# A change to a kernel

A Trainium2 kernel in raw Bass. Each change is traced through the code before it is run; then its result is given, and at the end why.

## The inputs

From the reference program:

~~~python
kernel_name = 'mk_decoder_preln_d1_seqx_r4_77c778'
~~~

The reference program's inputs, by name, type and shape:

~~~text
x: float32 [2, 1024, 256]
ctx_1024: float32 [2, 154, 256]
L0_attn_Wq: float32 [256, 256]
L0_attn_bq: float32 [256]
L0_attn_Wk: float32 [256, 256]
L0_attn_bk: float32 [256]
L0_attn_Wv: float32 [256, 256]
L0_attn_bv: float32 [256]
L0_xattn_g1: float32 [256]
L0_xattn_b1: float32 [256]
L0_xattn_g2: float32 [256]
L0_xattn_b2: float32 [256]
L0_xattn_Wq: float32 [256, 512]
L0_xattn_Wkv: float32 [256, 1024]
L0_xattn_Wout: float32 [512, 256]
L0_xattn_bout: float32 [256]
L0_ffn_Wr: float32 [256, 8]
L0_ffn_br: float32 [8]
L0_ffn_W1: float32 [8, 256, 256]
L0_ffn_b1: float32 [8, 256]
L0_ffn_W2: float32 [8, 256, 256]
L0_ffn_b2: float32 [8, 256]
~~~

## The kernel

This version passes the check below. Parts that the changes do not touch are left out, as marked.

~~~python
from contextlib import ExitStack
import concourse.bass as bass
from concourse import mybir
ALU = mybir.AluOpType
ACT = mybir.ActivationFunctionType
AX = mybir.AxisListType.X
F32 = mybir.dt.float32
F32R = mybir.dt.float32r
BF16 = mybir.dt.bfloat16
I32 = mybir.dt.int32
P = 128
B, S, D = 2, 1024, 256
M = 154
CT = 77
H, DH = 8, 64
E = 8
KB = D // P
TB = S // P
T = B * TB
N = B * S
# ... lines 21 to 24 left out
NBLK = H + H // HG
HM = H * M
REC = D + 4
# ... lines 28 to 32 left out
def at(off, n):
    return slice(off, off + n) if isinstance(off, int) else bass.ds(off, n)
def batch_of(t):
    return t // TB if isinstance(t, int) else (t >> 3).with_bounds(min_val=0, max_val=B - 1)
def known_zero(t):
    return isinstance(t, int) and t == 0
def build(nc, x, ctx_in, Wq, bq, Wk, bk, Wv, bv, g1, b1, g2, b2, WqX, Wkv, Wout, bout, Wr, br, W1, fb1, W2, fb2, out):
    X = x.rearrange("b (t p) d -> p (b t) d", p=P)
    OUT = out.rearrange("b s d -> (b s) d")
    slots = nc.dram_tensor("slots", [N, REC], F32)
# ... lines 43 to 45 left out
    with ExitStack() as whole:
        def sem(ctx, name):
            return ctx.enter_context(nc.semaphore(name))
        slab = whole.enter_context(nc.sbuf_tensor("slab", [P, SLAB], mybir.dt.uint8))
        origin = nc.sbuf_base - SLAB
        def lay(start, things):
            made = []
            for name, shape, dt in things:
                n = sizes[dt]
                for k in shape[1:]:
                    n *= k
                start = (start + 31) // 32 * 32
                made.append(nc.alloc_sbuf_tensor_at(name, shape, dt, offset=origin + start))
                start += n
            assert start <= SLAB, (start, SLAB)
            return made, start
        ps = whole.enter_context(nc.psum_tensor("ps", [P, 8, 512], F32))
        (ident, tri, ones, mhalf, tokens, cb, u, Ah, Al), end = lay(0, [
            ("ident", [P, P], F32), ("tri", [P, P], BF16), ("ones", [P, P], BF16), ("mhalf", [P, 4], F32),
            ("tokens", [P, T], I32),
            ("cb", [P, KB], F32),
            ("u", [P, T], F32),
            ("Ah", [P, KB, D], F32R), ("Al", [P, KB, D], F32R)])
        KW_AT = end = (end + 31) // 32 * 32
        (KWh, KWl), end = lay(end, [(f"KW{s}", [P, B * KB * HM], F32R) for s in "hl"])
        VW_AT = end
        (VWh, VWl), end = lay(end, [(f"VW{s}", [P, B * NBLK * D], F32R) for s in "hl"])
        XR_AT = end
        (xr,), end = lay(end, [("xr", [P, T * D], F32)])
        XT_AT = end
        (xhTh, xhTl), end = lay(end, [(f"xhT{s}", [P, B * KB * S], F32R) for s in "hl"])
        V_AT = end
        (Vh, Vl), TEMP = lay(end, [(f"V{s}", [P, T * D], F32R) for s in "hl"])
# ... lines 79 to 84 stand in the diff
        assert end <= VW_AT
        (wqx, wqTh, wqTl, wo, bqb, bkb, wqbk, prod), end = lay(VW_AT, [
            ("wqx", [P, KB, H * DH], F32), ("wqTh", [P, 4, D], F32R), ("wqTl", [P, 4, D], F32R), ("wo", [P, 4, D], F32),
            ("bqb", [P, D], F32), ("bkb", [P, D], F32), ("wqbk", [P, KB], F32), ("prod", [P, 5, D], F32)])
        assert end <= XR_AT
        (wv,), end = lay(V_AT + 14 * ROW, [("wv", [P, KB, D], F32)])
        assert end <= V_AT + T * ROW
        (wqr, wkr, aqh, akh, aql, akl), end = lay(V_AT + (T + 4) * ROW, [
            ("wqr", [P, KB, D], F32), ("wkr", [P, KB, D], F32), ("aqTh", [P, KB, D], F32R), ("akTh", [P, KB, D], F32R),
            ("aqTl", [P, KB, D], F32R), ("akTl", [P, KB, D], F32R)])
        assert end <= TEMP
        (kTh, kTl, vTh, vTl, vremh, vreml, woh, wol, wvh, wvl, xh, bvb, init, g2c, cst, cmv, crs, xst, xmv, xnm, xrs, qk), _ = lay(TEMP, [
# ... lines 97 to 103 left out
        with ExitStack() as ph:
# ... lines 105 to 108 left out
            Q = {n: sem(ph, "a_" + n) for n in names}
            x_in = [sem(ph, f"x_in{c}") for c in range(4)]
# ... lines 111 to 126 left out
            def pieces(q):
# ... lines 128 to 140 left out
                if kind == "kw":
                    _, k, h = q
# ... lines 143 to 155 left out
            def _(sp):
                wkv_in = Wkv.rearrange("(k p) e -> p k e", p=P)
                sp.dma_start(ctx_n[:], ctx_in.rearrange("b (a p) d -> p (b a) d", p=CT)).then_inc(Q["ctx_ld"], 16)
                sp.dma_start(xr3[:, 0:4, :], X[:, 0:4, :]).then_inc(x_in[0], 16)
                sp.dma_start(wqr[:], Wq.rearrange("(k p) e -> p k e", p=P)).then_inc(Q["wq_ld"], 16)
                sp.dma_start(wkr[:], Wk.rearrange("(k p) e -> p k e", p=P)).then_inc(Q["wk_ld"], 16)
                sp.dma_start(bqb[:], row(bq).broadcast_to([P, D])).then_inc(Q["bias_ld"], 16)
                sp.dma_start(bkb[:], row(bk).broadcast_to([P, D])).then_inc(Q["bias_ld"], 16)
                sp.dma_start(wv[:], Wv.rearrange("(k p) e -> p k e", p=P)).then_inc(Q["wv_ld"], 16)
                sp.dma_start(g2c[:, 0:KB], g2.rearrange("(k p) -> p k", p=P), allow_slow_non_contiguous=True).then_inc(Q["g2_ld"], 16)
                sp.dma_start(g2c[:, KB:2 * KB], b2.rearrange("(k p) -> p k", p=P), allow_slow_non_contiguous=True).then_inc(Q["g2_ld"], 16)
                sp.dma_start(wkv[:, :, keys], wkv_in[:, :, keys]).then_inc(Q["wk2_ld"], 16)
                sp.dma_start(wqx[:], WqX.rearrange("(k p) e -> p k e", p=P)).then_inc(Q["wqx_ld"], 16)
                sp.dma_start(wkv[:, :, values], wkv_in[:, :, values]).then_inc(Q["wv2_ld"], 16)
                sp.dma_start(xr3[:, 4:8, :], X[:, 4:8, :]).then_inc(x_in[1], 16)
                sp.dma_start(wo[:], Wout.rearrange("(j p) d -> p j d", p=P)).then_inc(Q["wo_ld"], 16)
                for c in range(2, 4):
                    sp.dma_start(xr3[:, 4 * c:4 * c + 4, :], X[:, 4 * c:4 * c + 4, :]).then_inc(x_in[c], 16)
                sp.dma_start(bvb[:], row(bv).broadcast_to([P, D])).then_inc(Q["bv_ld"], 16)
                sp.wait_ge(Q["init_done"], 2)
                for k in range(N // P):
                    sp.dma_start(slots[k * P:(k + 1) * P, :], init[:]).then_inc(slots_set, 16)
                sp.wait_ge(slots_set, 16 * (N // P))
            @block.gpsimd
            def _(pool):
# ... lines 181 to 212 left out
                def add_bv(c):
# ... lines 214 to 217 left out
                    g.tensor_tensor(xc, xc, bvb[:].rearrange("p (a d) -> p a d", a=1).broadcast_to([P, 4, D]), ALU.add).then_inc(Q["bv_done"], 1)
                for t in range(T):
# ... lines 220 to 229 left out
                    if t == 5:
# ... lines 231 to 233 left out
                        g.iota(init[:, REC - 1:REC].bitcast(I32), pattern=[[0, 1]], base=int(FAR), channel_multiplier=0).then_inc(Q["init_done"], 1)
                        g.iota(tokens[:], pattern=[[P, T]], base=0, channel_multiplier=1).then_inc(Q["iota_done"], 1)
# ... lines 236 to 239 left out
                    g.tensor_scalar(xh[:, t % 2, :], xr3[:, t, :], xnm[:, t:t + 1], xrs[:, t:t + 1], ALU.add, ALU.mult).then_inc(Q["xh_done"], 1)
# ... lines 241 to 244 left out
            def _(act):
                a = nc.scalar.activation
                def split_high(n):
                    ld, hi, raw = splits[n][:3]
                    act.wait_ge(Q[ld], 16)
                    a(hi, raw, ACT.Copy).then_inc(Q["split_hi"], 1)
                for q in items:
# ... lines 252 to 256 left out
                    if q == ("kv", 0):
                        split_high(2)
                        act.wait_ge(Q["dots_done"], 5)
                        for k in range(KB):
                            a(wvh[:, k, D:D + 2], wqbk[:, k:k + 1].broadcast_to([P, 2]), ACT.Copy).then_inc(Q["wcol_hi"], 1)
                    if q == ("T", 3):
                        split_high(3)
                    if kind == "T":
# ... lines 265 to 267 left out
                        a(dst, ps[:, t % 2, 0:D].rearrange("p (k n) -> p k n", k=KB), ACT.Copy).then_inc(Q["xt_hi"], 1)
                    elif kind == "V":
                        act.wait_ge(Q["v_mm"], t + 1)
                        a(Vh[:, t * D:(t + 1) * D], ps[:, 2 + t % 2, 0:D], ACT.Copy).then_inc(Q["v_hi"], 1)
                    else:
                        act.wait_ge(Q["unit_mm"], number[q] + 1)
                        if kind == "cn":
                            act.wait_ge(Q["g2_ld"], 32)
                            a(cnf[:, t, :], ps[:, 4 + number[q] % 4, 0:B * M], ACT.Identity, bias=g2c[:, KB + t:KB + t + 1],
                              scale=g2c[:, t:t + 1]).then_inc(Q["cn_aff"], 1)
                            act.wait_ge(Q["cn_aff"], t + 1)
                        src, hi, lo = pieces(q)
                        a(hi, src, ACT.Copy).then_inc(Q["unit_hi"], 1)
            @block.vector
            def _(dve):
                v = nc.vector
                def x_stats(tiles):
                    for t in tiles:
# ... lines 286 to 289 left out
                        if t % 4 == 3:
# ... lines 291 to 295 left out
                            v.tensor_scalar(xnm[:, 4 * c:t + 1], xmv[:, 4 * c:t + 1, 0], -1.0, None, ALU.mult).then_inc(Q["xvar"], 1)
# ... lines 297 to 312 left out
                for a in range(4):
                    v.tensor_scalar(ctx_n[:, a, :], ctx_n[:, a, :], cmv[:, a, 0:1], crs[:, a:a + 1],
                                    ALU.subtract, ALU.mult).then_inc(Q["cz"], 1)
                dve.wait_ge(Q["bias_ld"], 32)
                for n, (w, bias, to) in enumerate(((wqr[:, 0, :], bkb, wqbk[:, 0:1]), (wqr[:, 1, :], bkb, wqbk[:, 1:2]),
                                                   (wkr[:, 0, :], bqb, cb[:, 0:1]), (wkr[:, 1, :], bqb, cb[:, 1:2]),
                                                   (bqb[:], bkb, qk[:]))):
                    v.tensor_tensor_reduce(prod[:, n, :], w, bias[:], 1.0, 0.0, ALU.mult, ALU.add, to).then_inc(Q["dots_done"], 1)
# ... lines 321 to 349 left out
            def _(pe):
                def product(o, a, b, first=True, last=True):
                    nc.tensor.matmul(o, a[0], b[0], start=first, stop=False)
                    nc.tensor.matmul(o, a[0], b[1], start=False, stop=False)
                    return nc.tensor.matmul(o, a[1], b[0], start=False, stop=last)
                def unit(q):
# ... lines 356 to 392 left out
                    elif kind == "kw":
                        _, k, h = q
# ... lines 395 to 397 left out
                    elif kind == "vw":
                        _, b, j = q
# ... lines 400 to 436 left out
        PSC = D ** -0.5
        P2SC = DH ** -0.5
        with ExitStack() as ph:
            (GTh, GTl, Pr, PTh, PTl, P2, P2r, P2Th, P2Tl, x1s, x2s, rec, zn, xnTh, xnTl, z3, z3T, g1b, b1b, boutb, wr, brb, desc, base, sm, racc, oh, idx), _ = lay(TEMP, [
# ... lines 441 to 460 left out
                ("wr", [P, KB, E], F32),
                ("brb", [P, E], F32),
                ("desc", [P, E], F32),
                ("base", [P, E], F32),
                ("sm", [P, 160], F32),
                ("racc", [P, E], BF16),
                ("oh", [P, E], BF16),
                ("idx", [P, 1], I32)])
# ... lines 469 to 475 stand in the diff
            names = ("par_ld const_c g_mm g_hi g_lo s_mm s_max s_sh s_nb p_done rs_done tp_mm tp_hi tp_lo pv_mm "
                     "x1_done st1_done mv1_done v1_done r1_done z_done zg_done zn_done xb_done zt_mm xn_hi xn_lo "
                     "sim_mm max2 nb2_done exp2 rs2_done p2_done t2_mm t2_hi t2_lo out_mm x2_done st3_done mv3_done "
                     "v3_done r3_done z3_done zt3_mm zt3_sb lg_mm lg_done mx3_done nmx3_done e8_done w8_done wm_done "
                     "oh_done gate_done rg_done cnt_mm far_done pb_done q1_done q2_done slot_done idx_done racc_done "
                     "x2_out scattered idx_read token_set rec_x").split()
            Q = {n: sem(ph, n) for n in names}
            holes = [KW_AT, KW_AT + 4 * B * KB * HM, VW_AT, VW_AT + 4 * B * NBLK * D,
                     XT_AT, XT_AT + 4 * B * KB * S, V_AT, V_AT + 4 * T * D]
            W = {}
            for half in range(2):
                for n in range(2):
                    for part in range(3):
                        hole = holes[4 * half + 2 * n + min(part, 1)]
                        name, dt = f"W{n + 1}{('hi', 'lo', 'raw')[part]}{half}", (F32R, F32R, F32)[part]
                        (W[n, part, half],), _ = lay(hole, [(name, [P, E // 2, KB * D], dt)])
# ... lines 492 to 498 stand in the diff
                shares[s_] = (range(done, done + n_pool), range(done + n_pool, done + n_pool + n_dve))
                done += n_pool + n_dve
            assert done == len(order)
# ... lines 502 to 507 stand in the diff
                return (P2Thz, P2Tlz) if isinstance(t, int) and t == T - 1 else (P2Th, P2Tl)
            def piece(i, part):
                e, n = order[i]
                return W[n, part, e // (E // 2)][:, e % (E // 2), :]
            block = ph.enter_context(nc.Block())
            BIG = ps[:].rearrange("p b n -> p (b n)")
            def bank(i):
# ... lines 515 to 522 stand in the diff
                    slot(s, s % 2)
                with eng.Fori(*LOOP, 2) as s:
                    slot(s, 1)
                    slot(s + 1, 0)
                slot(LOOP[1], 1)
            def pairs(t):
                return t // 2 + 1 if isinstance(t, int) else (t >> 1) + 1
            def live(t):
                return not isinstance(t, int) or 0 <= t < T
            @block.sync
            def _(sp):
                sp.dma_start(g1b[:], row(g1).broadcast_to([P, D])).then_inc(Q["par_ld"], 16)
                sp.dma_start(b1b[:], row(b1).broadcast_to([P, D])).then_inc(Q["par_ld"], 16)
                sp.dma_start(boutb[:], row(bout).broadcast_to([P, D])).then_inc(Q["par_ld"], 16)
                sp.dma_start(wr[:], Wr.rearrange("(k p) e -> p k e", p=P)).then_inc(Q["par_ld"], 16)
# ... lines 538 to 552 stand in the diff
                def mm(o, a, b, first=False, last=False):
                    return nc.tensor.matmul(o, a, b, start=first, stop=last)
                def product(o, a, b, first=True, last=True):
                    mm(o, a[0], b[0], first)
                    mm(o, a[0], b[1])
                    return mm(o, a[1], b[0], False, last)
                def project(t):
                    if not isinstance(t, int) or t >= 2:
                        pe.wait_ge(Q["tp_lo"], 2 * (t - 1))
                    t_even = t if isinstance(t, int) else t.with_bounds(min_val=LOOP[0] + 1, max_val=T - 2)
                    for k in range(KB):
                        for d in range(KB):
                            o = at(batch_of(t) * ((KB - 1) * S) + d * S + t_even * P, 2 * P)
                            last = product(bank(4)[:, k * 2 * P:(k + 1) * 2 * P], (Ah[:, d, k * P:(k + 1) * P], Al[:, d, k * P:(k + 1) * P]),
                                           (xhTh[:, o], xhTl[:, o]), d == 0, d == KB - 1)
                    last.then_inc(Q["g_mm"], 1)
                def p_turn(t):
                    pe.wait_ge(Q["p_done"], t + 1)
                    if isinstance(t, int) and t + 1 >= T:
# ... lines 572 to 574 left out
                    if not isinstance(t, int) or t >= 3:
                        pe.wait_ge(Q["x2_done"], t - 2)
                    for n in range(TB):
                        last = nc.tensor.transpose(BIG[:, (3 * 4 + n) * P:(3 * 4 + n + 1) * P], Pr[:, n * P:(n + 1) * P], ident[:])
# ... lines 579 to 588 stand in the diff
                            h = (n - H) * HG
                            src = p2_of(t)[1][:, h:h + HG, :].rearrange("p h m -> p (h m)")
                            rows = RK
                        last = nc.tensor.transpose(BIG[0:rows, n * P:(n + 1) * P], src, ident[:])
                        if n % 4 == 3 or n == NBLK - 1:
                            last.then_inc(Q["t2_mm"], 1)
                def sim(t):
                    pe.wait_ge(Q["xn_lo"], t + 1)
                    b = batch_of(t)
                    for g in range(3):
                        if g == 2 and (not isinstance(t, int) or t >= 3):
# ... lines 600 to 608 left out
                def z3_turn(t):
# ... lines 610 to 612 left out
                    pe.wait_ge(Q["tp_lo"], 2 * T if isinstance(t, int) and t + 4 > T else 2 * (t + 4))
# ... lines 614 to 628 left out
                def logits(t):
                    if known_zero(t):
                        pe.wait_ge(Q["par_ld"], 80)
                    pe.wait_ge(Q["zt3_sb"], t + 1)
                    for k in range(KB):
                        last = mm(bank(4)[:, 0:E], z3T[:, k * P:(k + 1) * P], wr[:, k, :], k == 0, k == KB - 1)
                    last.then_inc(Q["lg_mm"], 1)
                def scores(t, odd):
                    pe.wait_ge(Q["g_lo"], pairs(t))
                    if not isinstance(t, int) or t >= 3:
                        pe.wait_ge(Q["t2_lo"], 3 * (t - 2) if not isinstance(t, int) or t - 2 <= T else 3 * T)
                    b = batch_of(t)
                    c = slice(odd * P, (odd + 1) * P)
# ... lines 642 to 648 stand in the diff
                    pe.wait_ge(Q["exp2"], 3 * T if isinstance(sim_tile, int) and sim_tile >= T else 3 * sim_tile + 3)
                    mm(bank(7)[:, 0:E], tri[:], oh[:], True, False)
                    mm(bank(7)[:, 0:E], ones[:], racc[:], False, True).then_inc(Q["cnt_mm"], 1)
                def outp(t, blocks):
# ... lines 653 to 655 left out
                    for n in blocks:
                        if n == 0:
                            pe.wait_ge(Q["tp_lo"], 2 * T if isinstance(t, int) and t + 3 > T else 2 * (t + 3))
                        if n % 4 == 0:
                            pe.wait_ge(Q["t2_lo"], 3 * t + n // 4 + 1)
                        rows = P if n < H else RK
# ... lines 662 to 667 left out
                def z_turn(t):
                    pe.wait_ge(Q["zn_done"], t + 1)
                    if not known_zero(t):
                        pe.wait_ge(Q["exp2"], 3 * (t - 1) + 1)
                    for k in range(KB):
                        d = slice(k * P, (k + 1) * P)
                        last = nc.tensor.transpose(bank(5)[:, d], zn[:, d], ident[:])
                    last.then_inc(Q["zt_mm"], 1)
                def slot(s, odd):
# ... lines 677 to 681 left out
                        sim(s - 2)
                    if live(s - 4):
                        z3_turn(s - 4)
                    if live(s - 1):
# ... lines 686 to 692 stand in the diff
                        count(s - 4, s - 2)
                    if live(s - 1):
                        z_turn(s - 1)
                    if odd and live(s + 1):
# ... lines 697 to 703 left out
                slots_of(pe, slot)
                p_turn(T - 1)
                p2_turn(T - 3)
                sim(T - 2)
# ... lines 708 to 715 stand in the diff
                z3_turn(T - 3)
                logits(T - 3)
                count(T - 3, T - 1)
                p2_turn(T - 1)
# ... lines 720 to 728 left out
            def _(act):
                a = nc.scalar.activation
                def p_hi(t):
                    for h in range(2):
                        act.wait_ge(Q["tp_mm"], 2 * t + h + 1)
                        a(PTh[:, h * 512:(h + 1) * 512], bank(3 + h), ACT.Copy).then_inc(Q["tp_hi"], 1)
                def p2_hi(t):
                    for g in range(3):
                        act.wait_ge(Q["t2_mm"], 3 * t + g + 1)
                        rows, n = (P, 512) if g < 2 else (RK, 256)
                        a(p2t_of(t)[0][0:rows, g * 512:g * 512 + n], bank(g)[0:rows, 0:n], ACT.Copy).then_inc(Q["t2_hi"], 1)
                def exp2(t):
                    for g in range(3):
                        act.wait_ge(Q["nb2_done"], 3 * t + g + 1)
                        for n in range(*SIMG[g]):
                            o = (n - SIMG[g][0]) * M
                            last = a(p2_of(t)[0][:, n * M:(n + 1) * M], bank(5 + g)[:, o:o + M], ACT.Exp, bias=nb2[:, n:n + 1], scale=P2SC,
# ... lines 746 to 756 stand in the diff
                        act.wait_ge(Q["gate_done"], t)
                    a(e8, lg, ACT.Exp, bias=nmx3, scale=1.0, accum_out=se).then_inc(Q["e8_done"], 1)
                def exps(t):
                    act.wait_ge(Q["s_nb"], t + 1)
# ... lines 761 to 767 stand in the diff
                def g_hi(t):
                    act.wait_ge(Q["g_mm"], pairs(t))
                    for k in range(KB):
                        last = a(GTh[:, k, :], bank(4)[:, k * 2 * P:(k + 1) * 2 * P], ACT.Identity, bias=cb[:, k:k + 1], scale=1.0)
                    last.then_inc(Q["g_hi"], 1)
                def weights_hi(s):
                    for share in shares[s]:
                        for i in share:
                            e, n = order[i]
                            act.wait_ge(w_ld[n, e // (E // 2)], 16)
                            a(piece(i, 0), piece(i, 2), ACT.Copy).then_inc(w_hi, 1)
                def slot(s, odd):
# ... lines 780 to 789 left out
                    if live(s - 1):
                        xn_hi(s - 1)
                    if odd and live(s + 1):
# ... lines 793 to 805 stand in the diff
                record(T - 3)
                gate(T - 3)
                weights_hi(T + 1)
                p2_hi(T - 1)
                record(T - 2)
                weights_hi(T + 2)
# ... lines 812 to 815 left out
            def _(pool):
                g = nc.gpsimd
                g.memset(racc[:], 0.0).then_inc(Q["const_c"], 1)
                g.iota(q8, pattern=[[1, E]], base=0, channel_multiplier=0, allow_small_or_imprecise_dtypes=True).then_inc(Q["const_c"], 1)
                pool.wait_ge(Q["const_c"], 2)
                g.tensor_scalar(desc[:], q8, -1.0, float(E), ALU.mult, ALU.add).then_inc(Q["const_c"], 1)
                g.tensor_scalar(base[:], q8, float(CAP), 0.0, ALU.mult, ALU.add).then_inc(Q["const_c"], 1)
                last_row = pool.to_reg(N - 1)
                pool.wait_ge(Q["par_ld"], 80)
                def affine(t):
# ... lines 826 to 828 left out
                    g.tensor_tensor(zn[:], zn[:], g1b[:], ALU.mult).then_inc(Q["zg_done"], 1)
                    pool.wait_ge(Q["zg_done"], t + 1)
                    g.tensor_tensor(zn[:], zn[:], b1b[:], ALU.add).then_inc(Q["zn_done"], 1)
                def residual(t):
                    g.tensor_tensor(xr[:, at(t * D, D)], x1s[:], boutb[:], ALU.add).then_inc(Q["xb_done"], 1)
                def norm(t):
                    pool.wait_ge(Q["rs2_done"], t + 1)
# ... lines 836 to 849 stand in the diff
                    g.tensor_tensor(r3_of(t), v3, mhalf[:, 0:1], ALU.pow).then_inc(Q["r3_done"], 1)
                def weights_lo(s):
                    for i in shares[s][0]:
                        pool.wait_ge(w_hi, i + 1)
                        g.tensor_tensor(piece(i, 1), piece(i, 2), piece(i, 0).bitcast(F32), ALU.subtract).then_inc(w_pool, 1)
                def slot(s, odd):
# ... lines 856 to 883 left out
            def _(dve):
                v = nc.vector
                def p_lo(t):
# ... lines 887 to 890 left out
                    v.reciprocal(rs, ssum).then_inc(Q["rs_done"], 1)
                def x2_p2lo(t, p):
                    def p2_lo(g):
                        if live(p):
                            dve.wait_ge(Q["t2_hi"], 3 * p + g + 1)
                            rows, n = (P, 512) if g < 2 else (RK, 256)
                            c = slice(g * 512, g * 512 + n)
                            p2h, p2l = p2t_of(p)
                            v.tensor_tensor(p2l[0:rows, c], bank(g)[0:rows, 0:n], p2h[0:rows, c].bitcast(F32), ALU.subtract).then_inc(Q["t2_lo"], 1)
                    if live(t):
                        dve.wait_ge(Q["out_mm"], t + 1)
                        dve.wait_ge(Q["xb_done"], t + 1)
                        if not known_zero(t):
                            dve.wait_ge(Q["rec_x"], t)
                            dve.wait_ge(Q["z3_done"], t)
                        v.tensor_tensor(x2s[:, 0:D], out_bank(t)[:, 0:D], xr[:, at(t * D, D)], ALU.add).then_inc(Q["x2_done"], 1)
                        dve.wait_ge(Q["x2_done"], t + 1)
                        dve.nop(nofuse=True)
                        v.bn_stats(st3, x2s[:, 0:D]).then_inc(Q["st3_done"], 1)
                    p2_lo(0)
                    if live(t):
                        dve.wait_ge(Q["st3_done"], t + 1)
                        dve.nop(nofuse=True)
                        v.bn_aggr(x2s[:, D:D + 2], st3).then_inc(Q["mv3_done"], 1)
                    p2_lo(1)
                    if live(t):
                        dve.wait_ge(Q["mv3_done"], t + 1)
                        v.tensor_scalar(v3, x2s[:, D + 1:D + 2], EPS, None, ALU.add).then_inc(Q["v3_done"], 1)
                    p2_lo(2)
                def max2(t):
                    for g in range(3):
# ... lines 922 to 926 left out
                        v.tensor_scalar(nb2[:, h0:h1], mx2[:, h0:h1], -P2SC, None, ALU.mult).then_inc(Q["nb2_done"], 1)
# ... lines 928 to 930 left out
                def x1_route1(t, r):
                    if live(t):
                        dve.wait_ge(Q["pv_mm"], t + 1)
                        dve.wait_ge(Q["rs_done"], t + 1)
                        if not known_zero(t):
                            dve.wait_ge(Q["xb_done"], t)
                        v.scalar_tensor_tensor(out=x1s[:], in0=bank(0)[:, 0:D], scalar=rs, in1=xr[:, at(t * D, D)], op0=ALU.mult,
                                               op1=ALU.add).then_inc(Q["x1_done"], 1)
                    if live(r):
                        if known_zero(r):
                            dve.wait_ge(Q["par_ld"], 80)
                        dve.wait_ge(Q["lg_mm"], r + 1)
                        v.tensor_tensor(lg, bank(4)[:, 0:E], brb[:], ALU.add).then_inc(Q["lg_done"], 1)
                    if live(t):
                        dve.wait_ge(Q["x1_done"], t + 1)
                        dve.nop(nofuse=True)
                        v.bn_stats(st1, x1s[:]).then_inc(Q["st1_done"], 1)
                    if live(r):
                        dve.wait_ge(Q["lg_done"], r + 1)
                        v.tensor_reduce(mx3, lg, AX, ALU.max).then_inc(Q["mx3_done"], 1)
                    if live(t):
                        dve.wait_ge(Q["st1_done"], t + 1)
                        dve.nop(nofuse=True)
                        v.bn_aggr(mv1, st1).then_inc(Q["mv1_done"], 1)
                    if live(r):
                        dve.wait_ge(Q["mx3_done"], r + 1)
                        v.tensor_scalar(nmx3, mx3, -1.0, None, ALU.mult).then_inc(Q["nmx3_done"], 1)
                    if live(t):
                        dve.wait_ge(Q["mv1_done"], t + 1)
                        v.tensor_scalar(v1, mv1[:, 1:2], 1.0 + EPS, EPS * EPS, ALU.mult, ALU.add).then_inc(Q["v1_done"], 1)
                def zee(t):
                    dve.wait_ge(Q["r1_done"], t + 1)
                    if not known_zero(t):
                        dve.wait_ge(Q["zt_mm"], t)
                    v.tensor_scalar(zn[:], x1s[:], mv1[:, 0:1], r1, ALU.subtract, ALU.mult).then_inc(Q["z_done"], 1)
                def recip2(t):
                    dve.wait_ge(Q["exp2"], 3 * t + 3)
                    v.reciprocal(rs2, ss2).then_inc(Q["rs2_done"], 1)
                def route2(t):
# ... lines 970 to 987 stand in the diff
                    dve.wait_ge(Q["s_sh"], t + 1)
                    v.tensor_scalar(nb, sh, ut, -PSC, ALU.subtract, ALU.mult).then_inc(Q["s_nb"], 1)
                def place(t):
                    dve.wait_ge(Q["cnt_mm"], t + 1)
                    cnt = bank(7)[:, 0:E]
                    v.tensor_scalar(far, cnt, float(CAP), FAR, ALU.is_ge, ALU.mult).then_inc(Q["far_done"], 1)
# ... lines 994 to 999 left out
                    v.tensor_tensor(far, far, oh[:], ALU.mult).then_inc(Q["q2_done"], 1)
                    dve.wait_ge(Q["q2_done"], t + 1)
                    v.tensor_reduce(slot_at, far, AX, ALU.add).then_inc(Q["slot_done"], 1)
                    dve.wait_ge(Q["slot_done"], t + 1)
                    dve.wait_ge(Q["rg_done"], t + 1)
# ... lines 1005 to 1011 stand in the diff
                def g_lo(t):
                    dve.wait_ge(Q["g_hi"], pairs(t))
                    for k in range(KB):
                        last = v.scalar_tensor_tensor(out=GTl[:, k, :], in0=bank(4)[:, k * 2 * P:(k + 1) * 2 * P], scalar=cb[:, k:k + 1],
                                                      in1=GTh[:, k, :].bitcast(F32), op0=ALU.add, op1=ALU.subtract)
                    last.then_inc(Q["g_lo"], 1)
                def zee3(t):
                    dve.wait_ge(Q["r3_done"], t + 1)
                    v.tensor_scalar(z3[:], x2s[:, 0:D], x2s[:, D:D + 1], r3_of(t), ALU.subtract, ALU.mult).then_inc(Q["z3_done"], 1)
# ... lines 1021 to 1024 left out
                def slot(s, odd):
# ... lines 1026 to 1046 left out
                    if odd and live(s + 1):
                        g_lo(s + 1)
                dve.wait_ge(Q["const_c"], 4)
                g_lo(0)
                slots_of(dve, slot)
                x2_p2lo(T - 4, T - 3)
                zee3(T - 4)
# ... lines 1054 to 1065 stand in the diff
                max2(T - 1)
                z3t_copy(T - 3)
                x1_route1(T, T - 3)
                recip2(T - 1)
                x2_p2lo(T, T - 2)
# ... lines 1071 to 1077 stand in the diff
                z3t_copy(T - 2)
                zee3(T - 1)
                x1_route1(T, T - 2)
                route2(T - 2)
                place(T - 2)
                z3t_copy(T - 1)
                x1_route1(T, T - 1)
# ... lines 1085 to 1103 stand in the diff
            R = {n: sem(ph, "e_" + n) for n in names}
            block = ph.enter_context(nc.Block())
            def steps(slot):
                for s in range(E + 1):
                    slot(s)
            def here(e):
                return 0 <= e < E
            def w_of(n, e):
# ... lines 1112 to 1121 stand in the diff
                    nc.tensor.matmul(o, a[0], b[0], start=first, stop=False)
                    nc.tensor.matmul(o, a[0], b[1], start=False, stop=False)
                    return nc.tensor.matmul(o, a[1], b[0], start=False, stop=last)
                pe.wait_ge(b1_ld, 16)
                nc.tensor.transpose(ps[:, 6, 0:E * KB], b1rows[:], ident[0:E * KB, 0:E * KB]).then_inc(R["b1_mm"], 1)
# ... lines 1127 to 1171 left out
            def _(act):
                a = nc.scalar.activation
                for e in range(1, E, 2):
                    act.dma_start(rec[e][:], slots[e * CAP:(e + 1) * CAP, :].rearrange("(i p) c -> p i c", p=P)).then_inc(rec_ld[e], 16)
                def gated(e):
# ... lines 1177 to 1179 left out
                    for i in range(2):
                        a(xg[e % 2][:, i, :], rec[e][:, i, 0:D], ACT.Identity, bias=nm[:, e, i:i + 1],
                          scale=rec[e][:, i, D + 1:D + 2]).then_inc(R["xg_done"], 1)
                def turned(e):
                    act.wait_ge(R["xt_mm"], e + 1)
                    a(dTh[e % 2][:], ps[:, e % 2, :].rearrange("p (k c) -> p k c", k=KB), ACT.Copy).then_inc(R["dt_hi"], 1)
                def slot(s):
                    j = s % 2
                    if here(s):
                        act.wait_ge(R["h_mm"], s + 1)
                        for f in range(KB):
                            last = a(hf[j][:, f, :], ps[:, 2 + j, f * CAP:(f + 1) * CAP], ACT.Relu,
                                     bias=b1c[:, s * KB + f:s * KB + f + 1], scale=1.0)
                        last.then_inc(R["hf_done"], 1)
                        act.wait_ge(R["hf_done"], s + 1)
                        a(hTh[j][:], hf[j][:], ACT.Copy).then_inc(R["ht_hi"], 1)
# ... lines 1196 to 1202 left out
                a(b1c[:], ps[:, 6, 0:E * KB], ACT.Copy).then_inc(R["b1_done"], 1)
# ... lines 1204 to 1209 left out
            def _(dve):
                v = nc.vector
                def shift(e):
                    dve.wait_ge(rec_ld[e], 16)
                    v.scalar_tensor_tensor(out=nm[:, e, :], in0=rec[e][:, :, D], scalar=-1.0, in1=rec[e][:, :, D + 1],
                                           op0=ALU.mult, op1=ALU.mult).then_inc(R["nm_done"], 1)
# ... lines 1216 to 1220 left out
                def slot(s):
# ... lines 1222 to 1227 left out
                    if here(s - 1):
                        e, j = s - 1, (s - 1) % 2
                        if e == 0:
                            dve.wait_ge(b2_ld, 16)
                        if e >= 2:
                            dve.wait_ge(token_out[j], 32 * (e // 2))
                        for i in range(2):
                            r = rec[e][:, i, :]
                            dve.wait_ge(R["o_mm"], 2 * e + i + 1)
                            v.tensor_tensor(res[j][:, i, :], ps[:, 4 + 2 * i + j, 0:D], b2r[:, e * D:(e + 1) * D], ALU.add).then_inc(R["t_done"], 1)
                            dve.wait_ge(R["t_done"], 2 * e + i + 1)
                            v.scalar_tensor_tensor(out=res[j][:, i, :], in0=res[j][:, i, :], scalar=r[:, D + 2:D + 3], in1=r[:, 0:D],
                                                   op0=ALU.mult, op1=ALU.add).then_inc(R["res_done"], 1)
# ... lines 1241 to 1246 left out
            def _(pool):
                g = nc.gpsimd
                last_row = pool.to_reg(N - 1)
# ... lines 1250 to 1256 left out
                for j in range(2):
                    pool.wait_ge(token_out[j], 16 * E)
# ... lines 1259 to 1275 left out
~~~

## The check

Each version is built for the chip and then run in the instruction-level simulator with its race detector on. The run must end, and the outputs must be finite and agree with the reference within bounds. A version can fail by a data race, a semaphore race, a deadlock, NaN or inf, wrong values, a read of memory that it has not written, or a refusal by the build. The simulator fills memory that was never written with NaN and refuses most reads of bytes that still belong to an earlier tile.

## Change 1, to the kernel above

~~~diff
--- before.py
+++ after.py
@@ -79,6 +79,8 @@
         xr3 = xr[:].rearrange("p (t c) -> p t c", c=D)
         ROW = 4 * D
         slots_set = sem(whole, "slots_set")
+        b1_ld = sem(whole, "b1_ld")
+        b2_ld = sem(whole, "b2_ld")
         (ctx_n, cnf, cnTh, cnTl, wkv, wkvh, wkvl), end = lay(KW_AT, [
             ("ctx_n", [CT, 4, D], F32), ("cnf", [P, KB, B * M], F32), ("cnTh", [P, KB, B * M], F32R), ("cnTl", [P, KB, B * M], F32R),
             ("wkv", [P, KB, 2 * H * DH], F32), ("wkvh", [P, KB, 2 * H * DH], F32R), ("wkvl", [P, KB, 2 * H * DH], F32R)])
@@ -469,7 +471,7 @@
             st1, mv1, r1, v1 = sm[:, 0:6], sm[:, 6:8], sm[:, 8:9], sm[:, 9:10]
             mx, sh, nb, ssum, rs = (sm[:, c:c + 1] for c in range(10, 15))
             mx2, nb2, ss2, rs2 = sm[:, 16:24], sm[:, 24:32], sm[:, 32:40], sm[:, 40:48]
-            st3, r3s, v3 = sm[:, 48:54], (sm[:, 54:55], sm[:, 112:113]), sm[:, 55:56]
+            st3, r3s, v3 = sm[:, 48:54], [sm[:, c:c + 1] for c in (54, 112, 113, 114)], sm[:, 55:56]
             lg, e8, w8 = sm[:, 56:64], sm[:, 64:72], sm[:, 72:80]
             mx3, nmx3, se, wm, slot_at = (sm[:, c:c + 1] for c in range(80, 85))
             far, pb, q8 = sm[:, 88:96], sm[:, 96:104], sm[:, 104:112]
@@ -492,7 +494,7 @@
             w_ld = {(n, half): sem(ph, f"w{n + 1}_ld{half}") for half in range(2) for n in range(2)}
             w_hi = sem(ph, "w_hi")
             w_pool = sem(ph, "w_pool")
-            SPLIT = {T - 1: (6, 0), T: (3, 1), T + 1: (2, 1), T + 2: (2, 1)}
+            SPLIT = {T - 1: (6, 0), T: (3, 0), T + 1: (2, 2), T + 2: (1, 2)}
             order = [(e, n) for e in range(E) for n in range(2)]
             shares, done = {}, 0
             for s_, (n_pool, n_dve) in SPLIT.items():
@@ -502,6 +504,13 @@
             (P2z, P2rz), _ = lay(XT_AT + 4 * KB * S, [("P2_last", [P, HM], F32), ("P2r_last", [P, H, REM], F32)])
             (P2Thz,), _ = lay(XT_AT + 4 * (B + 1) * KB * S, [("P2Th_last", [P, NBLK * P], F32R)])
             (P2Tlz,), _ = lay(V_AT + TB * ROW, [("P2Tl_last", [P, NBLK * P], F32R)])
+            (rec_last, idx_last), _ = lay(holes[1] + 4 * (E // 2) * KB * D, [("rec_last", [P, REC], F32), ("idx_last", [P, 1], I32)])
+            (b1rows,), _ = lay(holes[0] + 4 * (E // 2) * KB * D, [("b1rows", [E * KB, P], F32)])
+            (b2r,), _ = lay(XR_AT, [("b2r", [P, E * D], F32)])
+            def rec_of(t):
+                return rec_last if isinstance(t, int) and t == T - 1 else rec
+            def idx_of(t):
+                return idx_last if isinstance(t, int) and t == T - 1 else idx
             def p2_of(t):
                 return (P2z, P2rz) if isinstance(t, int) and t == T - 1 else (P2, P2r)
             def p2t_of(t):
@@ -515,8 +524,10 @@
                 return ps[:, i, :]
             def out_bank(t):
                 return bank(6 if isinstance(t, int) and t == T - 1 else 3)
+            def score_bank(t):
+                return 6 if isinstance(t, int) and t == 1 else 1
             def r3_of(t):
-                return r3s[isinstance(t, int) and t == T - 1]
+                return r3s[t - (T - 4) if isinstance(t, int) and t > T - 4 else 0]
             LOOP = (5, T - 1)
             def slots_of(eng, slot):
                 for s in range(LOOP[0]):
@@ -538,15 +549,18 @@
                 sp.dma_start(brb[:], row(br).broadcast_to([P, E])).then_inc(Q["par_ld"], 16)
                 def rows_out(t):
                     sp.wait_ge(Q["rec_x"], t + 1)
-                    sp.dma_start(OUT[at(t * P, P), :], rec[:, 0:D]).then_inc(Q["x2_out"], 16)
+                    sp.dma_start(OUT[at(t * P, P), :], rec_of(t)[:, 0:D]).then_inc(Q["x2_out"], 16)
                 with sp.Fori(0, TB) as t:
                     rows_out(t)
                 for half in range(2):
                     for n, w in enumerate((W1, W2)):
                         sp.dma_start(W[n, 2, half][:].rearrange("p e (k f) -> p e k f", k=KB),
                                      w[half * (E // 2):(half + 1) * (E // 2)].rearrange("e (k p) f -> p e k f", p=P)).then_inc(w_ld[n, half], 16)
-                with sp.Fori(TB, T) as t:
+                sp.dma_start(b1rows[:], fb1.rearrange("e (k p) -> (e k) p", p=P)).then_inc(b1_ld, 16)
+                sp.dma_start(b2r[:], fb2.rearrange("(a e) d -> a (e d)", a=1).broadcast_to([P, E * D])).then_inc(b2_ld, 16)
+                with sp.Fori(TB, T - 1) as t:
                     rows_out(t)
+                rows_out(T - 1)
                 sp.wait_ge(Q["x2_out"], 16 * T)
             @block.tensor
             def _(pe):
@@ -579,10 +593,11 @@
                         if n % 4 == 3:
                             last.then_inc(Q["tp_mm"], 1)
                 def p2_turn(t):
-                    pe.wait_ge(Q["p2_done"], t + 1)
                     pe.wait_ge(Q["x1_done"], T if isinstance(t, int) and t + 2 > T else t + 2)
                     pe.wait_ge(Q["p_done"], T if isinstance(t, int) and t + 3 > T else t + 3)
                     for n in range(NBLK):
+                        if n % 4 == 0:
+                            pe.wait_ge(Q["p2_done"], 3 * t + n // 4 + 1)
                         if n < H:
                             src, rows = p2_of(t)[0][:, n * M:n * M + P], P
                         else:
@@ -642,7 +657,7 @@
                     for h in range(2):
                         for k in range(KB):
                             o = at((b * KB + k) * S + h * 512, 512)
-                            last = product(bank(1 + h), (GTh[:, k, c], GTl[:, k, c]), (xhTh[:, o], xhTl[:, o]), k == 0, k == KB - 1)
+                            last = product(bank(score_bank(t) + h), (GTh[:, k, c], GTl[:, k, c]), (xhTh[:, o], xhTl[:, o]), k == 0, k == KB - 1)
                     last.then_inc(Q["s_mm"], 1)
                 def count(t, sim_tile):
                     pe.wait_ge(Q["oh_done"], t + 1)
@@ -686,7 +701,10 @@
                         pv(s - 1)
                     if live(s - 4):
                         logits(s - 4)
-                    scores(s, odd)
+                    if not (isinstance(s, int) and s == 1):
+                        scores(s, odd)
+                    if known_zero(s):
+                        scores(1, 1)
                     if live(s - 3):
                         outp(s - 3, range(OUT_SPLIT))
                     if live(s - 4):
@@ -708,8 +726,8 @@
                 z3_turn(T - 4)
                 pv(T - 1)
                 outp(T - 3, range(NBLK))
+                z_turn(T - 1)
                 logits(T - 4)
-                z_turn(T - 1)
                 count(T - 4, T - 2)
                 sim(T - 1)
                 p2_turn(T - 2)
@@ -746,11 +764,11 @@
                                      accum_out=ss2[:, n:n + 1])
                         last.then_inc(Q["exp2"], 1)
                 def record(t):
-                    if not known_zero(t):
+                    if not known_zero(t) and rec_of(t) is rec:
                         act.wait_ge(Q["scattered"], 16 * t)
                         act.wait_ge(Q["x2_out"], 16 * t)
                     act.wait_ge(Q["mv3_done"], t + 1)
-                    a(rec[:, 0:D + 1], x2s[:, 0:D + 1], ACT.Copy).then_inc(Q["rec_x"], 1)
+                    a(rec_of(t)[:, 0:D + 1], x2s[:, 0:D + 1], ACT.Copy).then_inc(Q["rec_x"], 1)
                 def gate(t):
                     act.wait_ge(Q["nmx3_done"], t + 1)
                     if not known_zero(t):
@@ -761,7 +779,8 @@
                     if not known_zero(t):
                         act.wait_ge(Q["tp_mm"], 2 * t)
                         act.wait_ge(Q["rs_done"], t)
-                    a(Pr[:], BIG[:, 512:1536], ACT.Exp, bias=nb, scale=PSC, accum_out=ssum).then_inc(Q["p_done"], 1)
+                    o = score_bank(t) * 512
+                    a(Pr[:], BIG[:, o:o + S], ACT.Exp, bias=nb, scale=PSC, accum_out=ssum).then_inc(Q["p_done"], 1)
                 def xn_hi(t):
                     act.wait_ge(Q["zt_mm"], t + 1)
                     a(xnTh[:], bank(5)[:, 0:D], ACT.Copy).then_inc(Q["xn_hi"], 1)
@@ -793,13 +812,13 @@
                         g_hi(s + 1)
                 g_hi(0)
                 slots_of(act, slot)
-                weights_hi(T - 1)
                 p_hi(T - 1)
                 p2_hi(T - 3)
+                weights_hi(T - 1)
                 exp2(T - 2)
                 record(T - 4)
+                xn_hi(T - 1)
                 gate(T - 4)
-                xn_hi(T - 1)
                 weights_hi(T)
                 exp2(T - 1)
                 p2_hi(T - 2)
@@ -836,14 +855,15 @@
                     p2, p2r = p2_of(t)
                     p3 = p2[:].rearrange("p (h m) -> p h m", h=H)
                     r3d = rs2.rearrange("p (h a) -> p h a", a=1)
-                    g.tensor_tensor(p3[:, :, 0:P], p3[:, :, 0:P], r3d.broadcast_to([P, H, P]), ALU.mult)
+                    for h in (slice(0, H // 2), slice(H // 2, H)):
+                        g.tensor_tensor(p3[:, h, 0:P], p3[:, h, 0:P], r3d[:, h, :].broadcast_to([P, H // 2, P]), ALU.mult).then_inc(Q["p2_done"], 1)
                     g.tensor_tensor(p2r[:], p3[:, :, P:M], r3d.broadcast_to([P, H, REM]), ALU.mult).then_inc(Q["p2_done"], 1)
                 def scatter(t):
                     pool.wait_ge(Q["idx_done"], t + 1)
                     pool.wait_ge(Q["token_set"], t + 1)
                     pool.nop(nofuse=True)
-                    g.indirect_dma_start(out=slots[:, :], out_offset=bass.IndirectOffsetOnAxis(ap=idx[:], axis=0),
-                                         in_=rec[:], in_offset=None, bounds_check=last_row,
+                    g.indirect_dma_start(out=slots[:, :], out_offset=bass.IndirectOffsetOnAxis(ap=idx_of(t)[:], axis=0),
+                                         in_=rec_of(t)[:], in_offset=None, bounds_check=last_row,
                                          oob_is_err=False, engine_sem=Q["idx_read"]).then_inc(Q["scattered"], 16)
                 def rstd3(t):
                     pool.wait_ge(Q["v3_done"], t + 1)
@@ -970,18 +990,19 @@
                     dve.wait_ge(Q["e8_done"], t + 1)
                     v.scalar_tensor_tensor(out=w8, in0=e8, scalar=1.0, in1=desc[:], op0=ALU.is_ge, op1=ALU.mult).then_inc(Q["w8_done"], 1)
                     dve.wait_ge(Q["rec_x"], t + 1)
-                    v.tensor_copy(rec[:, REC - 1:REC].bitcast(I32), tokens[:, at(t, 1)]).then_inc(Q["token_set"], 1)
-                    gt = rec[:, D + 2:D + 3]
+                    v.tensor_copy(rec_of(t)[:, REC - 1:REC].bitcast(I32), tokens[:, at(t, 1)]).then_inc(Q["token_set"], 1)
+                    gt = rec_of(t)[:, D + 2:D + 3]
                     v.reciprocal(gt, se).then_inc(Q["gate_done"], 1)
                     dve.wait_ge(Q["w8_done"], t + 1)
                     v.tensor_reduce(wm, w8, AX, ALU.max).then_inc(Q["wm_done"], 1)
                     dve.wait_ge(Q["wm_done"], t + 1)
                     v.tensor_scalar(oh[:], w8, wm, None, ALU.is_equal).then_inc(Q["oh_done"], 1)
                     dve.wait_ge(Q["gate_done"], t + 1)
-                    v.tensor_tensor(rec[:, D + 1:D + 2], r3_of(t), gt, ALU.mult).then_inc(Q["rg_done"], 1)
+                    v.tensor_tensor(rec_of(t)[:, D + 1:D + 2], r3_of(t), gt, ALU.mult).then_inc(Q["rg_done"], 1)
                 def smax(t):
                     dve.wait_ge(Q["s_mm"], t + 1)
-                    v.tensor_reduce(mx, BIG[:, 512:1536], AX, ALU.max).then_inc(Q["s_max"], 1)
+                    o = score_bank(t) * 512
+                    v.tensor_reduce(mx, BIG[:, o:o + S], AX, ALU.max).then_inc(Q["s_max"], 1)
                     dve.wait_ge(Q["s_max"], t + 1)
                     ut = u[:, at(t, 1)]
                     v.tensor_tensor(sh, mx, ut, ALU.add).then_inc(Q["s_sh"], 1)
@@ -1005,7 +1026,7 @@
                     dve.wait_ge(Q["racc_done"], t + 1)
                     if not known_zero(t):
                         dve.wait_ge(Q["idx_read"], t)
-                    v.tensor_copy(idx[:], slot_at).then_inc(Q["idx_done"], 1)
+                    v.tensor_copy(idx_of(t)[:], slot_at).then_inc(Q["idx_done"], 1)
                 def xn_lo(t):
                     dve.wait_ge(Q["xn_hi"], t + 1)
                     v.tensor_tensor(xnTl[:], bank(5)[:, 0:D], xnTh[:].bitcast(F32), ALU.subtract).then_inc(Q["xn_lo"], 1)
@@ -1054,12 +1075,13 @@
                 p_lo(T - 1)
                 max2(T - 2)
                 z3t_copy(T - 4)
-                x1_route1(T - 1, T - 4)
+                x1_route1(T - 1, T)
                 recip2(T - 2)
                 zee(T - 1)
-                route2(T - 4)
                 x2_p2lo(T - 3, T)
                 xn_lo(T - 1)
+                x1_route1(T, T - 4)
+                route2(T - 4)
                 zee3(T - 3)
                 place(T - 4)
                 weights_lo(T)
@@ -1071,7 +1093,8 @@
                 route2(T - 3)
                 place(T - 3)
                 weights_lo(T + 1)
-                x2_p2lo(T - 2, T - 1)
+                x2_p2lo(T, T - 1)
+                x2_p2lo(T - 2, T)
                 zee3(T - 2)
                 weights_lo(T + 2)
                 x2_p2lo(T - 1, T)
@@ -1085,19 +1108,17 @@
                 route2(T - 1)
                 place(T - 1)
         with ExitStack() as ph:
-            things = [("nm", [P, E, 2], F32), ("b2r", [P, E * D], F32), ("b1c", [P, E * KB], F32), ("b1rows", [E * KB, P], F32)]
+            things = [("nm", [P, E, 2], F32), ("b1c", [P, E * KB], F32)]
             for j in range(2):
                 things += [(f"xg{j}", [P, 2, D], F32), (f"dTh{j}", [P, KB, CAP], F32R), (f"dTl{j}", [P, KB, CAP], F32R),
                            (f"hf{j}", [P, KB, CAP], F32), (f"hTh{j}", [P, KB, CAP], F32R), (f"hTl{j}", [P, KB, CAP], F32R),
                            (f"res{j}", [P, 2, D], F32)]
-            (nm, b2r, b1c, b1rows, *by_parity), _ = lay(TEMP, things)
+            (nm, b1c, *by_parity), _ = lay(TEMP, things)
             xg, dTh, dTl, hf, hTh, hTl, res = zip(by_parity[:7], by_parity[7:])
             rec = []
             for half in range(2):
                 made, _ = lay(VW_AT + 4 * D * NBLK * (2 * half + 1), [(f"rec{e}", [P, 2, REC], F32) for e in range(4 * half, 4 * half + 4)])
                 rec += made
-            b1_ld = sem(ph, "b1_ld")
-            b2_ld = sem(ph, "b2_ld")
             rec_ld = [sem(ph, f"rec_ld{e}") for e in range(E)]
             token_out = [sem(ph, f"token_out{j}") for j in range(2)]
             names = "b1_mm b1_done nm_done xg_done xt_mm dt_hi dt_lo h_mm hf_done ht_hi ht_lo o_mm t_done res_done".split()
@@ -1112,10 +1133,8 @@
                 return [W[n, part, e // (E // 2)][:, e % (E // 2), :] for part in range(2)]
             @block.sync
             def _(sp):
-                sp.dma_start(b1rows[:], fb1.rearrange("e (k p) -> (e k) p", p=P)).then_inc(b1_ld, 16)
                 for e in range(0, E, 2):
                     sp.dma_start(rec[e][:], slots[e * CAP:(e + 1) * CAP, :].rearrange("(i p) c -> p i c", p=P)).then_inc(rec_ld[e], 16)
-                sp.dma_start(b2r[:], fb2.rearrange("(a e) d -> a (e d)", a=1).broadcast_to([P, E * D])).then_inc(b2_ld, 16)
             @block.tensor
             def _(pe):
                 def product(o, a, b, first, last):
~~~

### Trace

**1. The diff, hunk by hunk.**
- `b1_ld`, `b2_ld` move to the outer scope.
- `r3s` grows to columns 54, 112, 113, 114 of `sm`.
- `SPLIT` becomes (6,0),(3,0),(2,2),(1,2).
- New `rec_last`, `idx_last` (KWl hole), `b1rows` (KWh hole), `b2r` (XR_AT), with `rec_of`/`idx_of`.
- `score_bank(1)` is 6; `r3_of` spreads tiles 13..15.
- SP loads b1rows/b2r mid-phase and peels `rows_out(15)`.
- `p2_done` counts 3 per tile, in norm and in `p2_turn`.
- `scores(1, 1)` is issued in slot 0.
- Tail reorders: PE `z_turn(15)` before `logits(12)`; ACT `weights_hi(T-1)` later and `xn_hi(15)` before `gate(12)`; DVE moves `x1_route1`, `route2(12)`, and splits `x2_p2lo`.
- `record(15)` drops its waits.
- The last phase loses b2r, b1rows and their loads.

**2. Bytes of the new tensors.** A KW array is 4·2·2·1232 = 19712 bytes, 9856 per batch. W pieces take 4·4·512 = 8192 from each hole's start. `b1rows` takes 8192..8704 of KWh. `rec_last` takes 8192..9232 of KWl (260 floats) and `idx_last` starts at 9248. All stay below 9856, the batch 0 share if KW is batch-major; the KW indexing is left out, but the W pieces already use 8192 bytes of that share. `b2r` is 8·256·4 = 8192 bytes, exactly xr tiles 0..7. The last phase's records start at VW_AT + 10240 and do not meet these.

**3. Are those bytes free when the DMAs write?** SP issues them after `rows_out(7)`, so after `rec_x` >= 8. `record(7)` waits `mv3_done` 8, which follows `x2_done` 8, the last read of xr tile 7. x2(7) also waits `out_mm` 8, and outp(7) lies behind sim(7), the last batch 0 reader of KW. Both regions are dead. Later x1/x2 read tiles 8 and up only. The readers wait `b1_ld` 16 and `b2_ld` 16, each with one DMA per semaphore, so no partial counts mix.

**4. Is every column of `rec_last` written before use?** `record(15)` writes 0..256, `rg` 257, the reciprocal 258, the token copy 259; that is all 260. `rows_out(15)` waits `rec_x` 16 and reads 0..255. `scatter(15)` waits `idx_done` 16 and `token_set` 16, and `place` waited `rg_done`. `idx_last` is written by `place(15)`. Tile 15 is a plain integer in all of these, since `Fori(TB, T - 1)` stops at 14 and the slot loop ends at 14.

**5. `record(15)` without its waits.** It overwrites neither `rec` nor anything the earlier DMAs read. Now scatter(14) and scatter(15) may be in flight together on `scattered`. Does a wait lie between? `record(14)` waits 16·14, when only 14 scatters can have been issued; `record(15)` waits on nothing there. So no intermediate threshold can be met by mixed increments. The same holds for `x2_out`, whose last waiter asks 16·T. Both scatters target `slots`, but the position within an expert (count plus racc) gives every token its own row, and out-of-range rows are dropped. How the detector judges two indirect writes is something the Trainium skill does not say; the destinations really are disjoint.

**6. `p2_done`.** NBLK is 10 (banks of 4, 4, 2 blocks). Norm posts heads 0..3, heads 4..7, then the remainder. PE waits 3t+1 at n=0, 3t+2 at n=4, 3t+3 at n=8. Tile 0: 1, 2, 3; tile 7: 22, 23, 24; tile 15: 46, 47, 48. Blocks 8 and 9 read `P2r`, the third write. The broadcast shapes are [P,4,128] on both sides. One engine increments. No printed line holds another waiter.
Does `rs2` stay safe? `recip2(15)` follows `x1_route1(T, T-3)`, which waits `lg_mm` 14; PE issues `logits(13)` after `p2_turn(14)`, which waited for 45. `recip2(14)` follows `pv_mm` 16, which is behind `p2_turn(13)`. Both are closed.

**7. Scores of tile 1 in banks 6 and 7.** Slot 0 issues scores(0) to banks 1, 2, then scores(1) to 6, 7; `g_lo` 1 covers the pair, and c = 128..256. Slot 1 skips its own call, so `s_mm` goes 1, 2, 3 in tile order. `smax(1)` and `exps(1)` read BIG from 3072 to 4096, exactly banks 6 and 7. GT is rewritten by `g_hi(2)` only after `g_mm` 2, whose project stands later on PE, so after scores(1). The next user of banks 6, 7 is sim(0) in slot 2. The lines opening a slot are left out, but as in the tail order (`p_turn(T-1)`, `p2_turn(T-3)`, `sim(T-2)`) `p_turn` stands before `sim`, and `p_turn(1)` waits `p_done` 2, after exps(1) and so after smax(1). Count on bank 7 begins only in slot 4.

**8. r3 slots.** Column 54 serves tiles up to 12, then 112, 113, 114; q8 ends at 111 and nothing printed uses 113 or 114. With `x2_p2lo(13)` ahead of `route2(12)`, rstd3(13) writes 112 while `rg(12)` still reads 54. This is the hazard the extra columns remove.

**9. The DVE/PE/ACT tail, as a cycle search.** DVE: x1(15) needs pv(15). zee(15) needs `r1_done`. x2(13) needs `out_mm` 14 (PE before z_turn(15)), `rec_x` 13 (ACT record(12), before xn_hi(15)) and `z3_done` 13 (earlier on DVE). xn_lo(15) needs xn_hi(15), which needs z_turn(15); that needs `zn_done` 16 and `exp2` 43, both issued earlier. Then `x1_route1(T,12)` needs `lg_mm` 13, after z_turn(15) on PE; gate(12) comes after xn_hi on ACT. No edge points back.
x2s: x2(13) waits two of its readers, record(12) and zee3(12). Bank 5: z_turn(15) follows exp2(14) group 0, and sim(15) waits `xn_lo` 16.

**10. The Pool side, largely left out.** In the old code zee3(13), behind xn_lo(15), preceded place(12), so Pool already had affine(15) and rstd3(13) before scatter(12); the new order asks no more. For the split p2_lo(15): formerly p2_lo(0) and (1) already stood ahead of v3(14), so norm(15) before rstd3(14) was already required. `weights_hi(T-1)` now follows p2_hi(13), which needs norm(13); recip2(13) is not in the DVE tail, which places norm(13) in slot 15, ahead of Pool's tail weights. That placement is inferred.

**11. Weights split.** 6+3+4+3 = 16, so the assertion holds. DVE takes 11, 12 after ACT's `weights_hi(T+1)` and 14, 15 after `weights_hi(T+2)`. ACT reaches the latter after p2_hi(15) and record(14), which DVE's p2_lo(15) and x2(14) do not need reversed.

**12. Weighing.** No printed line gives a fault. The riskiest new access is scores(1) in banks 6 and 7, closed by `pe.wait_ge(Q["p_done"], t + 1)` in `p_turn(1)`. Remaining doubt lies in Pool's unseen order and in the two overlapping scatters. The forecast is a pass.

Verdict before the run: it passes the check (chance of passing: 82 in 100).

### Result

The version passed the check.

## Why change 1 passed

A near version failed with a data race:

~~~text
RaceCondition: Single-core race (core 0)
WRITE(idx_1197) without proper synchronization with prior op READ(idx_1197) that updates scattered to 240, but this WRITE only waited on scattered >= 224.
Prior Instruction I-3623 :  PL DMACopy out=[dt.float32@slots_set:[[260, 2048], [1, 260]]] in=[dt.float32@rec_1181_set:[[260, 128], [1, 260]], dt.int32@idx_1197_set:[[1, 128], [1, 1]], R[Pool_val_2047_3438]] queue=qPoolDynamic mode=Copy oob_is_err=False cce_op=AluOpType.bypass single_packet=False ant_dge_precooked=False  update:S[scattered]+=16 update:S[idx_read]++1
[cut]
~~~

From that version to this one:

~~~diff
--- before.py
+++ after.py
@@ -505,9 +505,11 @@
             (P2Thz,), _ = lay(XT_AT + 4 * (B + 1) * KB * S, [("P2Th_last", [P, NBLK * P], F32R)])
             (P2Tlz,), _ = lay(V_AT + TB * ROW, [("P2Tl_last", [P, NBLK * P], F32R)])
-            (rec_last,), _ = lay(holes[1] + 4 * (E // 2) * KB * D, [("rec_last", [P, REC], F32)])
+            (rec_last, idx_last), _ = lay(holes[1] + 4 * (E // 2) * KB * D, [("rec_last", [P, REC], F32), ("idx_last", [P, 1], I32)])
             (b1rows,), _ = lay(holes[0] + 4 * (E // 2) * KB * D, [("b1rows", [E * KB, P], F32)])
             (b2r,), _ = lay(XR_AT, [("b2r", [P, E * D], F32)])
             def rec_of(t):
                 return rec_last if isinstance(t, int) and t == T - 1 else rec
+            def idx_of(t):
+                return idx_last if isinstance(t, int) and t == T - 1 else idx
             def p2_of(t):
                 return (P2z, P2rz) if isinstance(t, int) and t == T - 1 else (P2, P2r)
@@ -861,5 +863,5 @@
                     pool.wait_ge(Q["token_set"], t + 1)
                     pool.nop(nofuse=True)
-                    g.indirect_dma_start(out=slots[:, :], out_offset=bass.IndirectOffsetOnAxis(ap=idx[:], axis=0),
+                    g.indirect_dma_start(out=slots[:, :], out_offset=bass.IndirectOffsetOnAxis(ap=idx_of(t)[:], axis=0),
                                          in_=rec_of(t)[:], in_offset=None, bounds_check=last_row,
                                          oob_is_err=False, engine_sem=Q["idx_read"]).then_inc(Q["scattered"], 16)
@@ -1025,5 +1027,5 @@
                     if not known_zero(t):
                         dve.wait_ge(Q["idx_read"], t)
-                    v.tensor_copy(idx[:], slot_at).then_inc(Q["idx_done"], 1)
+                    v.tensor_copy(idx_of(t)[:], slot_at).then_inc(Q["idx_done"], 1)
                 def xn_lo(t):
                     dve.wait_ge(Q["xn_hi"], t + 1)
~~~

The change drops `record(15)`'s waits: the guard `rec_of(t) is rec` skips `scattered` >= 16·15 = 240. That wait also covered the index buffer. In the kernel before the change `place(15)` follows `route2(15)`, which waits `rec_x` 16, hence `record(15)`, hence `scattered` 240: scatter(14) had finished with `idx` before it was overwritten. After the drop the newest such wait behind `place(15)` is `record(14)`'s, 16·14 = 224.

The near version kept one `idx`. Its message says just this: a write of `idx_1197` against the indirect copy that updates `scattered` to 240, with only `scattered` >= 224 waited on. The pair is likely `v.tensor_copy(idx[:], slot_at)` of tile 15 against scatter(14).

The wait on `idx_read` (15 at that point) did not satisfy the detector; that rule comes from the message. The DMA page says a DMA's full completion count is what shows it is done, and does not describe `engine_sem`. Whether `idx_read` would suffice on a chip is not run.

Here `return idx_last if isinstance(t, int) and t == T - 1 else idx` gives tile 15 its own word, used by `place` and `scatter` alike. Tiles up to 14 keep the `scattered` wait through `record(t)`.

The trace in hindsight. The forecast was right. Step 4 comes nearest, naming `idx_last` as written by `place(15)`; step 5 examined the dropped waits but only for what `record(15)` itself overwrites, for the semaphores' counts and for the two scatters' destinations. Neither says that the dropped `scattered` wait also ordered the rewrite of `idx`, and step 12 ranks banks 6 and 7 as the riskiest access, so the main risk was closed only in part.



Steps 7 and 10 rest partly on left-out lines, and step 10 says its placement of norm(13) is inferred; step 2 assumes batch-major KW. The pass settles, for the checker, the doubt over two scatters in flight and over Pool's unseen order.

To carry over. When a completion wait is dropped because one buffer of a DMA got its own copy, list every operand that DMA reads, its index tile included, and check that each later writer of them still has a wait on that completion or a separate buffer.
